# A change to a kernel

A Trainium2 kernel in raw Bass. Each change is traced through the code before it is run; then its result is given, and at the end why.

## The inputs

From the reference program:

~~~python
kernel_name = 'mk_vit_tower_d1_tok_img1024_r4_8304e5'
~~~

The reference program's inputs, by name, type and shape:

~~~text
x: float32 [32, 3, 128, 128]
L0_tok_W: float32 [768, 256]
L0_attn_W_qkv: float32 [256, 3072]
L0_attn_W_out: float32 [1024, 256]
L0_ffn_ln1_g: float32 [256]
L0_ffn_ln1_b: float32 [256]
L0_ffn_ln2_g: float32 [256]
L0_ffn_ln2_b: float32 [256]
L0_ffn_wq: float32 [256, 256]
L0_ffn_bq: float32 [256]
L0_ffn_wk: float32 [256, 256]
L0_ffn_bk: float32 [256]
L0_ffn_wv: float32 [256, 256]
L0_ffn_bv: float32 [256]
L0_ffn_wo: float32 [256, 256]
L0_ffn_bo: float32 [256]
L0_ffn_gate_w: float32 [256, 8]
L0_ffn_gate_b: float32 [8]
L0_ffn_w1: float32 [8, 256, 1024]
L0_ffn_b1: float32 [8, 1024]
L0_ffn_w2: float32 [8, 1024, 256]
L0_ffn_b2: float32 [8, 256]
~~~

## The kernel

This version passes the check below. Parts that the changes do not touch are left out, as marked.

~~~python
from contextlib import ExitStack
import concourse.bass as bass
from concourse import mybir
from concourse.alu_op_type import AluOpType as ALU
F32 = mybir.dt.float32
I32 = mybir.dt.int32
U32 = mybir.dt.uint32
ACT = mybir.ActivationFunctionType
AX_X = mybir.AxisListType.X
P = 128
IMAGES, CHANNELS, IMG, PATCH = 32, 3, 128, 16
GRID = IMG // PATCH
TOKENS = GRID * GRID
HID = 256
KH = HID // P
FEATURES = CHANNELS * PATCH * PATCH
FT = FEATURES // P
GROUP = 4
GROUPS = IMAGES // GROUP
GT = GROUP * TOKENS
# ... lines 21 to 24 left out
HEADS, D1, D2 = 16, 64, 16
PAIRS = HEADS // 2
HD = HEADS * D1
KO = HD // P
EXPERTS, FFN = 8, 1024
KF = FFN // P
# ... lines 31 to 36 left out
class Part:
    PHASES = {"start": "n", "first": "cn", "body": "cfn", "final": "cf", "last": "f"}
    def __init__(self, kind, i=None):
        self.kind = kind
        self.i = i
        phases = self.PHASES[kind]
        at = {"start": -1, "first": 0, "body": None if i is None else i + 1, "final": GROUPS - 1, "last": GROUPS}[kind]
        self.c = at if "c" in phases else None
        self.f = at - 1 if "f" in phases else None
        self.n = at + 1 if "n" in phases else None
class Ring:
# ... lines 48 to 58 left out
    def _before(self, part, b, which):
        start, first, body, final = (self._count(kind, b)[which] for kind in ("start", "first", "body", "final"))
        return {
# ... lines 62 to 65 left out
            "last": start + first + (GROUPS - 2) * body + final,
# ... lines 67 to 70 left out
    def bank(self, part, step):
        return self.banks[self._where(part.kind, step) % 2]
# ... lines 73 to 76 left out
    def wait_full(self, engine, part, step):
        engine.wait_ge(self.full[self._where(part.kind, step) % 2], self._at(part, step, 0, 1))
    def wait_read(self, engine, part, step):
        engine.wait_ge(self.emptied[self._where(part.kind, step) % 2], self._at(part, step, 1, 1))
    def wait_read_in_previous(self, engine, part, step):
        tails = set()
        for kind in {"body": ("first", "body"), "final": ("body",), "last": ("final",)}[part.kind]:
            n = self._where(kind, step)
            tails.add((n % 2, self._count(kind, n % 2)[1] - self._count(kind, n % 2, n + 1)[1]))
# ... lines 86 to 89 left out
    def emptied_of(self, part, step):
        return self.emptied[self._where(part.kind, step) % 2]
def vit_tower(nc, x, tok_w, qkv_w, out_w, ln1_g, ln1_b, ln2_g, ln2_b, wq, bq, wk, bk, wv, bv, wo, bo,
              gate_w, gate_b, w1, b1, w2, b2, out):
    ctx = ExitStack()
    with ctx:
        def sb(name, shape, dt=F32, where=ctx):
            return where.enter_context(nc.sbuf_tensor(name, shape, dt))
        def sem(name):
            return ctx.enter_context(nc.semaphore(name))
# ... lines 100 to 102 left out
        bo_row = sb("bo_row", [P, HID])
        gate_b_row = sb("gate_b_row", [P, EXPERTS])
        columns = sb("columns", [P, ROWS])
# ... lines 106 to 112 stand in the diff
        wait_carrier_pool = sb("wait_carrier_pool", [P, 4])
        iota_expert = sb("iota_expert", [P, EXPERTS])
        iota_tile = sb("iota_tile", [P, SLOT_TILES])
# ... lines 116 to 118 left out
        def column(name, k, rows=slice(0, P)):
            return columns[rows, COLUMNS[name] + k:COLUMNS[name] + k + 1]
        tower = ExitStack()
        images_here = ExitStack()
        image_rows = sb("image_rows", [BANDS, PATCH, IMG], where=images_here)
        patch_rows = sb("patch_rows", [BANDS, GRID, PATCH, PATCH], where=images_here)
        images_here.close()
# ... lines 126 to 132 stand in the diff
        v_w = sb("v_w", [P, KH, HD], where=tower)
        out_w_sb = sb("out_w_sb", [P, KO, HID], where=tower)
# ... lines 135 to 141 stand in the diff
        zT = sb("zT", [P, KH, GT], where=tower)
        h2 = sb("h2", [P, 2, HID], where=tower)
        fprobs = sb("fprobs", [P, 2, PAIRS, 2, TOKENS], where=tower)
# ... lines 145 to 151 stand in the diff
        wo_sb = sb("wo_sb", [P, KH, HID], where=tower)
        gate_w_sb = sb("gate_w_sb", [P, KH, EXPERTS], where=tower)
        u = sb("u", [P, 2, HID], where=tower)
        u_bo = sb("u_bo", [P, 2, HID], where=tower)
        z1 = sb("z1", [P, 2, HID], where=tower)
        z2 = z1
        hnT = sb("hnT", [P, KH, GT], where=tower)
        hn2T = hnT
        fq = sb("fq", [P, KH, GT], where=tower)
        fkT = sb("fkT", [P, KH, GT], where=tower)
        fv_heads = sb("fv_heads", [P, 2, HEADS, 2 * D2], where=tower)
        fprobsT = sb("fprobsT", [P, HEADS, P], where=tower)
        vectors_here = ExitStack()
        vector_rows = sb("vector_rows", [ROWS, P], where=vectors_here)
        vectors_here.close()
        foT = sb("foT", [P, 2, KH, P], where=tower)
        x2 = sb("x2", [P, 2, HID], where=tower)
        small = {}
        for n in ("a", "u", "1", "2"):
            small[n] = (sb(f"stats_{n}", [P, 2, 6], where=tower), sb(f"moments_{n}", [P, 2, 2], where=tower),
                        sb(f"var_eps_{n}", [P, 2], where=tower), sb(f"rstd_{n}", [P, 2], where=tower))
        soft = {}
        for n in ("c", "f"):
            soft[n] = tuple(sb(f"{what}_{n}", [P, GROUP, PAIRS], where=tower) for what in ("max", "sum", "rsum"))
        tower.close()
        experts = ExitStack()
        expert_w = sb("expert_w", [P, EXPERTS, KH * FFN + KF * HID], where=experts)
# ... lines 179 to 202 left out
        turn = Ring(nc, ctx, "turn", [
# ... lines 204 to 206 left out
        proj = Ring(nc, ctx, "proj", [
            ("qk0", "c", 1), ("qk1", "c", 1), ("qk2", "c", 1), ("qk3", "c", 1), ("fqk0", "f", 1), ("fqk1", "f", 1),
            ("fv0", "f", 1), ("fv1", "f", 1), ("qk4", "c", 1), ("qk5", "c", 1), ("qk6", "c", 1), ("qk7", "c", 1), ("v00", "c", 1),
            ("v01", "c", 1), ("v10", "c", 1), ("v11", "c", 1), ("wo0", "f", 1), ("wo1", "f", 1), ("out0", "c", 1),
            ("gate0", "f", 1), ("gate1", "f", 1), ("tok0", "n", 1), ("tok1", "n", 1), ("out1", "c", 1)])
        score = Ring(nc, ctx, "score", [("fs0", "f", 1), ("fs1", "f", 1), ("fs2", "f", 1), ("fs3", "f", 1),
# ... lines 213 to 215 left out
        consts_made = sem("consts_made")
# ... lines 217 to 222 left out
        qkv_sorted = sem("qkv_sorted")
# ... lines 224 to 227 left out
        blocks_zero = sem("blocks_zero")
# ... lines 229 to 237 left out
        fq_heads_ready = sem("fq_heads_ready")
# ... lines 239 to 266 left out
        by_token = features[:, 1:1 + GROUP * FEATURES].rearrange("p (n a) -> p n a", a=FOLD)
        def patches_of(n, half):
            at = n * PATCH * PATCH + 1 - half
            return (features[half * TOKENS:(half + 1) * TOKENS, at:at + PATCH * PATCH],
# ... lines 271 to 276 stand in the diff
            return per_group(FEATURE_LOADS, group, FEATURE_LOADS - FEATURE_LOADS // GROUP)
        block = ctx.enter_context(nc.Block())
        @block.sync
        def _(sync):
            def load_images(g):
                src = x[bass.ds(g * GROUP, GROUP)].rearrange("b c (i r) w -> (b c i) r w", i=GRID)
                sync.dma_start(image_rows[:], src).then_inc(image_landed, 16)
            def load_features(g, channels):
                sync.wait_ge(patch_rows_ready, g + 1)
                for n in channels:
                    for half in range(2):
                        sync.dma_start(*patches_of(n, half)).then_inc(features_landed, 16)
# ... lines 289 to 292 left out
            load_features(0, range((GROUP - 1) * CHANNELS))
            sync.dma_start(out_w_sb[:], out_w.rearrange("(c p) h -> p c h", p=P)).then_inc(out_w_landed, 16)
            def next_group(g):
                sync.wait_ge(image_used, g)
                load_images(g)
                load_features(g, range(GROUP * CHANNELS))
            next_group(1)
            sync.wait_ge(empty_row_made, 2)
            sync.dma_start(slot_rows.rearrange("(s p) h -> p s h", p=P),
                           empty_row[:].unsqueeze(1).broadcast_to([P, SLOT_TILES, KEPT])).then_inc(slots_cleared, 16)
            with sync.Fori(2, GROUPS) as g:
                next_group(g)
            def load_expert(e):
                sync.dma_start(expert_w1[:, e], w1[e].rearrange("(k p) f -> p k f", p=P))\
                    .then_inc(expert_landed[e], 16)
                sync.dma_start(expert_w2[:, e], w2[e].rearrange("(c p) h -> p c h", p=P))\
                    .then_inc(expert_landed[e], 16)
            proj.wait_read(sync, Part("final"), "out1")
            for e in range(EXPERTS - 1):
                load_expert(e)
            for j in range(2):
                proj.wait_read(sync, Part("last"), f"gate{j}")
            sync.wait_ge(normed_kept, TILES)
            def load_slot_tile(s, buffer):
                sync.dma_start(slot_in[:, buffer], slot_rows[bass.ds(s * P, P), :]).then_inc(slot_in_landed[buffer], 16)
            def next_slot_tile(s, buffer):
# ... lines 319 to 325 left out
            load_expert(EXPERTS - 1)
            with sync.Fori(0, (SLOT_TILES - 3) // 2) as pair:
                next_slot_tile(2 * pair, 0)
                next_slot_tile(2 * pair + 1, 1)
            next_slot_tile(SLOT_TILES - 3, 0)
        @block.gpsimd
# ... lines 332 to 338 stand in the diff
            pool.iota(iota_expert[:], pattern=[[1, EXPERTS]], base=0, channel_multiplier=0,
                      allow_small_or_imprecise_dtypes=True)
            pool.iota(iota_tile[:], pattern=[[1, SLOT_TILES]], base=0, channel_multiplier=0,
                      allow_small_or_imprecise_dtypes=True)
            pool.iota(iota_128[:], pattern=[[P, TILES]], base=0, channel_multiplier=0,
                      allow_small_or_imprecise_dtypes=True).then_inc(consts_made, 1)
            pool.wait_ge(consts_made, 1)
            pool.affine_select(out=identity[:], in_=identity[:], compare_op=ALU.not_equal, fill=1.0, base=0,
# ... lines 347 to 357 stand in the diff
            pool.memset(empty_row[:, 2 * HID:], float(NOBODY)).then_inc(empty_row_made, 1)
            pool.memset(fprobsT[:], 0.0)
            pool.memset(fv_heads[:], 0.0).then_inc(fv_heads_zero, 1)
            pool.wait_ge(patch_rows_ready, 1)
            for n in range((GROUP - 1) * CHANNELS, GROUP * CHANNELS):
                for half in range(2):
                    pool.dma_start(*patches_of(n, half)).then_inc(last_image_landed, 16)
            pool.wait_ge(qkv_landed, 32)
# ... lines 366 to 372 stand in the diff
                pool.wait_ge(norm[n]["moments"], per_group(2, group, 2))
                pool.tensor_tensor(var_eps[:], moments[:, :, 1], eps[:], ALU.add).then_inc(norm[n]["var_eps"], 1)
                pool.wait_ge(norm[n]["var_eps"], per_group(1, group, 1))
                pool.tensor_tensor(rstd[:], var_eps[:], minus_half[:], ALU.pow).then_inc(norm[n]["rstd"], 1)
            def scale_probs(n, tile, b, group):
                pool.wait_ge(softmax[n]["rsum"], per_group(GROUP, group, b + 1))
                rows = of_image(tile, b)
                pool.tensor_tensor(rows, rows, soft[n][2][:, b].unsqueeze(2).broadcast_to([P, PAIRS, TOKENS]),
                                   ALU.mult).then_inc(softmax[n]["probs"], 1)
            def bo_to_u(part):
                pool.wait_ge(norm["u"]["out"], per_group(2, part.f, 2))
                for j in range(2):
                    pool.tensor_tensor(u_bo[:, j], u[:, j], bo_row[:], ALU.add).then_inc(u_bo_ready, 1)
            def queries_by_head(part, images):
# ... lines 387 to 400 stand in the diff
                    pool.tensor_tensor(kept_all[:, bass.ds(part.f * 2 + j, 1), HID:2 * HID], h2[:, j:j + 1], x2[:, j:j + 1],
                                       ALU.add)\
# ... lines 403 to 407 left out
            def work(part):
# ... lines 409 to 419 left out
                if c is not None:
                    for b in range(GROUP):
# ... lines 422 to 428 left out
            work(Part("start"))
            for name, src in (("ln1_g", ln1_g), ("ln1_b", ln1_b), ("ln2_g", ln2_g), ("ln2_b", ln2_b),
                              ("bq", bq), ("bk", bk), ("bv", bv)):
                pool.dma_start(vector_rows[COLUMNS[name]:COLUMNS[name] + KH],
                               src.rearrange("(k p) -> k p", p=P)).then_inc(vectors_landed, 16)
# ... lines 434 to 437 left out
            for tile, src in ((wq_sb, wq), (wk_sb, wk), (wv_sb, wv), (wo_sb, wo), (gate_w_sb, gate_w)):
                pool.dma_start(tile[:], src.rearrange("(k p) h -> p k h", p=P)).then_inc(small_w_landed, 16)
# ... lines 440 to 457 left out
            def base(s, buffer, pair):
# ... lines 459 to 463 left out
            def store(s, buffer):
                pool.wait_ge(slot_based, s + 1)
                pool.wait_ge(slot_out_ready, s + 1)
                pool.tensor_tensor(wait_carrier_pool[:, buffer:buffer + 1], eps[:, 0:1], eps[:, 0:1], ALU.add)
# ... lines 468 to 477 left out
            def slot_tile(s, buffer, pair):
                pool.wait_ge(slot_out_stored, 16 * s)
                pool.tensor_tensor(wait_carrier_pool[:, 2 + buffer:3 + buffer], eps[:, 0:1], eps[:, 0:1], ALU.add)
                base(s + 1, 1 - buffer, pair + 1)
# ... lines 482 to 489 left out
        def _(dve):
# ... lines 491 to 497 left out
            def normed(n, dst, src, group):
                dve.wait_ge(norm[n]["rstd"], per_group(1, group, 1))
                for j in range(2):
                    dve.tensor_scalar(dst[:, j], src[:, j], small[n][1][:, j, 0:1], small[n][3][:, j:j + 1],
                                      ALU.subtract, ALU.mult).then_inc(norm[n]["out"], 1)
            def minus_max(n, tile, b, part, step, group):
                score.wait_full(dve, part, step)
                scores = score.bank(part, step)[:].rearrange("p (h t) -> p h t", h=PAIRS)
                dve.tensor_reduce(soft[n][0][:, b], scores, AX_X, ALU.max).then_inc(softmax[n]["max"], 1)
                dve.wait_ge(softmax[n]["max"], per_group(GROUP, group, b + 1))
                dve.tensor_tensor(of_image(tile, b), scores,
                                  soft[n][0][:, b].unsqueeze(2).broadcast_to([P, PAIRS, TOKENS]), ALU.subtract)\
                    .then_inc(score.emptied_of(part, step), 1)
            def row_sums(n, tile, b, group):
                dve.wait_ge(softmax[n]["exp"], per_group(GROUP, group, b + 1))
                dve.tensor_reduce(soft[n][1][:, b], of_image(tile, b), AX_X, ALU.add)\
                    .then_inc(softmax[n]["sum"], 1)
                dve.wait_ge(softmax[n]["sum"], per_group(GROUP, group, b + 1))
                dve.reciprocal(soft[n][2][:, b], soft[n][1][:, b]).then_inc(softmax[n]["rsum"], 1)
            def from_ring(ring, part, step, dst, src):
                ring.wait_full(dve, part, step)
                dve.tensor_copy(dst, src(ring.bank(part, step))).then_inc(ring.emptied_of(part, step), 1)
# ... lines 520 to 527 stand in the diff
                dve.tensor_copy(patch_rows[:], image_rows[:].rearrange("p r (j w) -> p j r w", j=GRID))\
                    .then_inc(patch_rows_ready, 1)
            def qk_out(part, m):
# ... lines 531 to 540 stand in the diff
                dve.tensor_tensor(h2[:, j], proj.bank(part, f"out{j}")[:, 0:HID], h2[:, j], ALU.add)\
                    .then_inc(proj.emptied_of(part, f"out{j}"), 1)
            def work(part):
# ... lines 544 to 562 left out
                if f is not None:
                    proj.wait_full(dve, part, "fqk1")
                    bank = proj.bank(part, "fqk1")
                    dve.tensor_scalar(fq[:, 1], bank[:, 0:GT], column("bq", 1), None, ALU.add)
                    dve.tensor_scalar(fkT[:, 1], bank[:, GT:2 * GT], column("bk", 1), None, ALU.add)\
                        .then_inc(proj.emptied_of(part, "fqk1"), 1)
# ... lines 569 to 602 left out
                if f is not None:
# ... lines 604 to 607 left out
                    ins.then_inc(mix.emptied_of(part, "fo1"), 1)
# ... lines 609 to 611 left out
                if f is not None:
                    for j in range(2):
                        dve.wait_ge(u_bo_ready, per_group(2, f, j + 1))
                        proj.wait_full(dve, part, f"wo{j}")
                        dve.tensor_tensor(x2[:, j], proj.bank(part, f"wo{j}")[:, 0:HID], u_bo[:, j], ALU.add)\
                            .then_inc(proj.emptied_of(part, f"wo{j}"), 1)
# ... lines 618 to 629 left out
                if f is not None:
                    for j in range(2):
                        proj.wait_full(dve, part, f"gate{j}")
                        dve.tensor_tensor(logits_all[:, bass.ds(f * 2 + j, 1)],
                                          proj.bank(part, f"gate{j}")[:, 0:EXPERTS].unsqueeze(1),
                                          gate_b_row[:].unsqueeze(1), ALU.add)\
                            .then_inc(proj.emptied_of(part, f"gate{j}"), 1)
# ... lines 637 to 647 left out
            by_patch(0)
            dve.wait_ge(qkv_landed, 32)
            by_kind = qkv_raw[:].rearrange("p k (m c s) -> p k s m c", m=PAIRS, s=3)
# ... lines 651 to 660 stand in the diff
            dve.wait_ge(rows_landed, 32)
            dve.wait_ge(columns_ready, 1)
            with dve.Fori(0, GROUPS - 2) as i:
                work(Part("body", i))
            work(Part("final"))
            work(Part("last"))
# ... lines 667 to 671 left out
            last = Part("last")
            for j in range(2):
                proj.wait_read(dve, last, f"gate{j}")
            dve.wait_ge(normed_kept, TILES)
            by_tile = [P, TILES, EXPERTS]
            ranks_of = iota_expert[:].unsqueeze(1).broadcast_to(by_tile)
            then(dve.tensor_reduce(r_max[:], logits_all[:], AX_X, ALU.max))
            then(dve.tensor_tensor(r_cand[:], logits_all[:], r_max[:].unsqueeze(2).broadcast_to(by_tile), ALU.is_lt))
            then(dve.scalar_tensor_tensor(r_cand[:], r_cand[:], float(EXPERTS), ranks_of, ALU.mult, ALU.add))
            then(dve.tensor_reduce(r_first[:], r_cand[:], AX_X, ALU.min))
            dve.tensor_tensor(chosen[:].rearrange("p e t -> p t e"), r_first[:].unsqueeze(2).broadcast_to(by_tile),
                              ranks_of, ALU.is_equal).then_inc(chosen_ready, 1)
            dve.wait_ge(ranks_ready, 2)
            ranks = score.banks[0][:, 0:EXPERTS * TILES].rearrange("p (e t) -> p e t", e=EXPERTS)
            totals = score.banks[1][:, 0:EXPERTS * TILES]
            totals_3d = totals.rearrange("p (e t) -> p e t", e=EXPERTS)
            flat = lambda tile: tile[:].rearrange("p e t -> p (e t)")
            then(dve.tensor_tensor_scan(flat(r_incl), ones[:], totals, 0.0, ALU.mult, ALU.add))
            then(dve.tensor_tensor(r_excl[:], r_incl[:], totals_3d, ALU.subtract))
            then(dve.tensor_reduce(r_count[:], totals_3d, AX_X, ALU.add))
            by_expert = [P, EXPERTS, TILES]
            then(dve.tensor_tensor(r_work[:], r_count[:].unsqueeze(2).broadcast_to(by_expert),
                                   iota_128[:].unsqueeze(1).broadcast_to(by_expert), ALU.is_gt))
            then(dve.tensor_reduce(r_tiles[:], r_work[:], AX_X, ALU.add))
            then(dve.tensor_tensor_scan(r_end[:], ones[:, 0:EXPERTS], r_tiles[:], 0.0, ALU.mult, ALU.add))
            then(dve.tensor_tensor(r_shift[:], r_end[:], r_tiles[:], ALU.subtract))
            then(dve.scalar_tensor_tensor(r_shift[:], r_shift[:], float(P), r_excl[:, :, 0], ALU.mult, ALU.subtract))
            then(dve.tensor_tensor(r_work[:], ranks, r_excl[:], ALU.add))
# ... lines 700 to 723 left out
            def midT_half(s):
                dve.wait_ge(midT_full[1], s + 1)
                dve.wait_ge(b1_ready, s + 1)
                for n in range(KF // 2):
                    c = KF // 2 + n
                    ins = dve.tensor_scalar(midT[:, c], score.banks[1][:, n * P:(n + 1) * P], b1_now[:, c:c + 1], 0.0,
                                            ALU.add, ALU.max)
                ins.then_inc(midT_ready[1], 1)
            def rows_out(s, buffer, first=False):
# ... lines 733 to 736 left out
                dve.tensor_tensor(slot_out[:], mix.banks[0][:, 0:HID], slot_base[:, buffer], ALU.add)\
# ... lines 738 to 759 left out
        def _(act):
            def from_ring(ring, part, step, dst, src):
                ring.wait_full(act, part, step)
                act.activation(dst, src(ring.bank(part, step)), ACT.Copy).then_inc(ring.emptied_of(part, step), 1)
            def exps(n, tile, b, part, step, scale):
                score.wait_read(act, part, step)
                act.activation(of_image(tile, b), of_image(tile, b), ACT.Exp, scale=scale).then_inc(softmax[n]["exp"], 1)
# ... lines 767 to 784 stand in the diff
                    for j in range(2):
                        from_ring(turn, part, f"zT{j}", zT[:, :, j * P:(j + 1) * P],
                                  lambda bank: bank[:, 0:HID].rearrange("p (k t) -> p k t", k=KH))
                    qk_out(part, 0)
                    qk_out(part, 2)
                if f is not None:
                    turn.wait_full(act, part, "hnT")
                    for k in range(KH):
                        ins = act.activation(hnT[:, k], turn.bank(part, "hnT")[:, k * GT:(k + 1) * GT], ACT.Identity,
                                             scale=column("ln1_g", k), bias=column("ln1_b", k))
                    ins.then_inc(turn.emptied_of(part, "hnT"), 1)
                    proj.wait_full(act, part, "fqk0")
                    bank = proj.bank(part, "fqk0")
                    act.activation(fq[:, 0], bank[:, 0:GT], ACT.Identity, bias=column("bq", 0))
                    act.activation(fkT[:, 0], bank[:, GT:2 * GT], ACT.Identity, bias=column("bk", 0))\
                        .then_inc(proj.emptied_of(part, "fqk0"), 1)
                    for j in range(2):
                        proj.wait_full(act, part, f"fv{j}")
                        by_pair = proj.bank(part, f"fv{j}")[:, 0:HID].rearrange("p (g s d) -> p g s d", s=2, d=D2)
                        pairs = fv_heads[:, j].rearrange("p (g s) (r d) -> p g s r d", s=2, d=D2)
                        for side in range(2):
                            ins = act.activation(pairs[:, :, side, side], by_pair[:, :, side], ACT.Copy)
                        ins.then_inc(proj.emptied_of(part, f"fv{j}"), 1)
                if c is not None:
                    qk_out(part, 4)
                if f is not None:
                    exps("f", fprobs, 0, part, "fs0", D2 ** -0.5)
                if c is not None:
                    qk_out(part, 6)
                if f is not None:
                    exps("f", fprobs, 1, part, "fs1", D2 ** -0.5)
                if c is not None:
                    from_ring(proj, part, "v00", v_sb[:, 0, 0:512], lambda bank: bank[:])
                if f is not None:
                    even_image_blocks(part, ("fpT00", "fpT01"), fprobsT)
                    exps("f", fprobs, 2, part, "fs2", D2 ** -0.5)
                    exps("f", fprobs, 3, part, "fs3", D2 ** -0.5)
                if c is not None:
                    exps("c", probs, 0, part, "s0", D1 ** -0.5)
                    exps("c", probs, 1, part, "s1", D1 ** -0.5)
                if f is not None:
# ... lines 826 to 829 left out
                    ins.then_inc(mix.emptied_of(part, "fo0"), 1)
# ... lines 831 to 834 left out
                if c is not None:
                    exps("c", probs, 2, part, "s2", D1 ** -0.5)
                    exps("c", probs, 3, part, "s3", D1 ** -0.5)
# ... lines 838 to 841 left out
                if f is not None:
                    turn.wait_full(act, part, "z2T")
                    for k in range(KH):
                        ins = act.activation(hn2T[:, k], turn.bank(part, "z2T")[:, k * GT:(k + 1) * GT], ACT.Identity,
                                             scale=column("ln2_g", k), bias=column("ln2_b", k))
                    ins.then_inc(turn.emptied_of(part, "z2T"), 1)
                if c is not None:
                    if f is not None:
                        act.wait_ge(residual_kept, per_group(2, f, 2))
                    act.activation(h2[:], h1[:], ACT.Copy).then_inc(h1_moved, 1)
# ... lines 852 to 855 left out
                    from_ring(proj, part, "tok0", h1[:, 0], lambda bank: bank[:, 0:HID])
            act.wait_ge(qkv_landed, 32)
            by_kind = qkv_raw[:].rearrange("p k (m c s) -> p k s m c", m=PAIRS, s=3)
# ... lines 859 to 865 stand in the diff
            with act.Fori(0, GROUPS - 2) as i:
                work(Part("body", i))
            work(Part("final"))
            work(Part("last"))
            def mid_half(s):
                act.wait_ge(mid_full[0], s + 1)
                act.activation(mid[:, 0:512], proj.banks[0][:], ACT.Copy).then_inc(mid_ready[0], 1)
            def midT_half(s):
                act.wait_ge(midT_full[0], s + 1)
                act.wait_ge(b1_ready, s + 1)
                for c in range(KF // 2):
                    ins = act.activation(midT[:, c], score.banks[0][:, c * P:(c + 1) * P], ACT.Relu, bias=b1_now[:, c:c + 1])
# ... lines 878 to 884 left out
        def _(pe):
            def group_of(out_ap, pairs):
# ... lines 887 to 892 stand in the diff
                pe.wait_ge(features_landed, features_of(part.n))
                for j in range(2):
# ... lines 895 to 898 left out
            def turn_rows(part, step, rows, ready, count):
                turn.wait_empty(pe, part, step)
                for j in range(2):
                    pe.wait_ge(ready, per_group(2, count, j + 1))
                    for k in range(KH):
                        ins = pe.transpose(turn.bank(part, step)[:, k * GT + j * P:k * GT + (j + 1) * P],
                                           rows[:, j, k * P:(k + 1) * P], identity[:])
                ins.then_inc(turn.full_of(part, step), 1)
            def turn_z(part):
                for j in range(2):
                    pe.wait_ge(norm["a"]["out"], per_group(2, part.c, j + 1))
                    turn.wait_empty(pe, part, f"zT{j}")
                    for k in range(KH):
                        ins = pe.transpose(turn.bank(part, f"zT{j}")[:, k * P:(k + 1) * P], z[:, j, k * P:(k + 1) * P],
                                           identity[:])
                        if (j, k) == (0, 0):
                            ins.then_inc(image_used, 1)
                    ins.then_inc(turn.full_of(part, f"zT{j}"), 1)
            def qk(part, m):
                step = f"qk{m}"
                if m == 0:
                    for j in range(2):
                        turn.wait_read(pe, part, f"zT{j}")
                proj.wait_empty(pe, part, step)
                for s in range(2):
                    ins = group_of(proj.bank(part, step)[:, s * GT:(s + 1) * GT],
                                   [(qk_w[:, k, m, s], zT[:, k]) for k in range(KH)])
                ins.then_inc(proj.full_of(part, step), 1)
            def values(part, j):
                for half in range(2):
                    step = f"v{j}{half}"
                    proj.wait_empty(pe, part, step)
                    for k in range(KH):
                        ins = pe.matmul(proj.bank(part, step)[:], zT[:, k, j * P:(j + 1) * P],
                                        v_w[:, k, half * 512:(half + 1) * 512], start=(k == 0), stop=(k == KH - 1))
                    ins.then_inc(proj.full_of(part, step), 1)
            def scores(part, b):
                if b == 0:
                    proj.wait_read(pe, part, "qk6")
# ... lines 938 to 957 stand in the diff
                for g in range(2):
                    step = f"{'f' if n == 'f' else ''}pT{j}{g}"
                    turn.wait_empty(pe, part, step)
                    for q in range(4):
                        m = 4 * g + q
                        ins = pe.transpose(turn.bank(part, step)[:, q * P:(q + 1) * P],
                                           tile[:, j, m].rearrange("p b t -> p (b t)"), identity[:])
                    ins.then_inc(turn.full_of(part, step), 1)
            def mix_values(part, j):
                for g in range(2):
                    turn.wait_read(pe, part, f"pT{j}{g}")
                    proj.wait_read(pe, part, f"v{j}{g}")
                for g in range(2):
                    step = f"o{j}{g}"
                    mix.wait_empty(pe, part, step)
                    for n in range(8):
                        h = 8 * g + n
                        rows = slice(h % 2 * D1, (h % 2 + 1) * D1)
                        ins = pe.matmul(mix.bank(part, step)[rows, n // 2 * P:(n // 2 + 1) * P],
                                        v_sb[:, j, h * D1:(h + 1) * D1], probsT[:, h], start=True, stop=True)
                    ins.then_inc(mix.full_of(part, step), 1)
            def fmix_values(part, j):
                for g in range(2):
                    turn.wait_read(pe, part, f"fpT{j}{g}")
# ... lines 982 to 984 left out
                for h in range(HEADS):
                    k, at = divmod(h * D2, P)
                    at -= at % (2 * D2)
                    ins = pe.matmul(mix.bank(part, step)[at:at + 2 * D2, k * P:(k + 1) * P], fv_heads[:, j, h],
# ... lines 989 to 1001 left out
            def fqkv(part):
                turn.wait_read(pe, part, "hnT")
# ... lines 1004 to 1014 left out
            def gate(part):
                turn.wait_read(pe, part, "z2T")
# ... lines 1017 to 1021 left out
            def work(part):
# ... lines 1023 to 1084 left out
                if f is not None:
                    gate(part)
                if n is not None:
# ... lines 1088 to 1094 stand in the diff
            first = Part("first")
            work(first)
            for g in range(2):
                turn.wait_read(pe, first, f"pT1{g}")
            pe.wait_ge(vectors_landed, 128)
            pe.transpose(turn.banks[0][:, 0:ROWS], vector_rows[:], identity[0:ROWS, 0:ROWS]).then_inc(columns_turned, 1)
            pe.wait_ge(columns_ready, 1)
            pe.wait_ge(small_w_landed, 80)
            with pe.Fori(0, GROUPS - 2) as i:
                work(Part("body", i))
            work(Part("final"))
            work(Part("last"))
            pe.wait_ge(chosen_ready, 1)
            flat = chosen[:].rearrange("p e t -> p (e t)")
            pe.matmul(score.banks[0][:, 0:EXPERTS * TILES], earlier[:], flat, start=True, stop=True).then_inc(ranks_ready, 1)
            pe.matmul(score.banks[1][:, 0:EXPERTS * TILES], ones[:], flat, start=True, stop=True).then_inc(ranks_ready, 1)
# ... lines 1111 to 1113 left out
            def turn_in(s, buffer, pair):
                pe.wait_ge(slot_in_landed[buffer], (pair + 1) * 16)
                for k in range(KH):
                    ins = pe.transpose(turn.banks[0][:, k * P:(k + 1) * P], slot_in[:, buffer, k * P:(k + 1) * P],
                                       identity[:])
                ins.then_inc(slot_inT_full, 1)
            def up(s, e):
                pe.wait_ge(experts_resident, e + 1)
                pe.wait_ge(slot_inT_ready, s + 1)
                for half in range(2):
                    group_of(proj.banks[half][:],
                             [(slot_inT[:, k], expert_w[:, bass.ds(e, 1), k * FFN + half * 512:k * FFN + (half + 1) * 512])
                              for k in range(KH)]).then_inc(mid_full[half], 1)
            def turn_mid(s):
                for half in range(2):
                    pe.wait_ge(mid_ready[half], s + 1)
                    for n in range(KF // 2):
                        at = (half * KF // 2 + n) * P
                        ins = pe.transpose(score.banks[half][:, n * P:(n + 1) * P], mid[:, at:at + P], identity[:])
                    ins.then_inc(midT_full[half], 1)
            def down(s, e):
                for half in range(2):
                    pe.wait_ge(midT_ready[half], s + 1)
# ... lines 1137 to 1173 left out
~~~

## The check

Each version is built for the chip and then run in the instruction-level simulator with its race detector on. The run must end, and the outputs must be finite and agree with the reference within bounds. A version can fail by a data race, a semaphore race, a deadlock, NaN or inf, wrong values, a read of memory that it has not written, or a refusal by the build. The simulator fills memory that was never written with NaN and refuses most reads of bytes that still belong to an earlier tile. The race detector takes semaphore waits and drains, with what follows from them, as order. Queue order serves between TensorE's matmuls and transposes, except in the row-tile case below; on another engine it does not order a compute instruction's write after an earlier compute instruction's read, whatever the distance. It also counts as data races, when nothing orders them, two engines on one PSUM bank and 32-partition quadrant, reads included; two matmuls from different row tiles of one tiling mode into one bank and quadrant; and two Pool instructions in which different Q7 cores both read or both write the same 16 partitions, the cores being counted from each operand's start partition. A wait on an engine's compute instruction covers its earlier compute instructions. Most reads of SBUF or PSUM bytes last written under another tensor's name are refused, padding included.

## Change 1, to the kernel above

~~~diff
--- before.py
+++ after.py
@@ -106,7 +106,8 @@
         identity = sb("identity", [P, P])
         earlier = sb("earlier", [P, P])
         ones = sb("ones", [P, P])
-        head_mask = sb("head_mask", [P, HEADS // KH])
+        head_of = sb("head_of", [P, HEADS // KH])
+        head_mask = sb("head_mask", [P, HEADS // KH // 2])
         minus_half = sb("minus_half", [P, 2])
         eps = sb("eps", [P, 2])
         wait_carrier = sb("wait_carrier", [P, 1])
@@ -126,7 +127,6 @@
         oT = sb("oT", [P, 2, KO, P], where=tower)
         probs = sb("probs", [P, 2, PAIRS, 2, TOKENS], where=tower)
         features = sb("features", [P, GROUP * FEATURES + 2], where=tower)
-        kT = sb("kT", [P, PAIRS, GT], where=tower)
         v_sb = sb("v_sb", [P, 2, HD], where=tower)
         tok_w_sb = sb("tok_w_sb", [P, FT, HID], where=tower)
         qk_w = sb("qk_w", [P, KH, PAIRS, 2, P], where=tower)
@@ -135,7 +135,7 @@
         raw_here = ExitStack()
         qkv_raw = sb("qkv_raw", [P, KH, 3 * HD], where=raw_here)
         raw_here.close()
-        q_diag = sb("q_diag", [P, PAIRS, GROUP, P], where=tower)
+        qkT = sb("qkT", [P, PAIRS, 2, GT], where=tower)
         probsT = sb("probsT", [P, HEADS, P], where=tower)
         h1 = sb("h1", [P, 2, HID], where=tower)
         z = sb("z", [P, 2, HID], where=tower)
@@ -145,7 +145,7 @@
         empty_here = ExitStack()
         empty_row = sb("empty_row", [P, KEPT], where=empty_here)
         empty_here.close()
-        fq_heads = sb("fq_heads", [P, 2, KH, HEADS // KH, TOKENS], where=tower)
+        fq_heads = sb("fq_heads", [P, GROUP, KH, HEADS // KH // 2, TOKENS], where=tower)
         wq_sb = sb("wq_sb", [P, KH, HID], where=tower)
         wk_sb = sb("wk_sb", [P, KH, HID], where=tower)
         wv_sb = sb("wv_sb", [P, KH, HID], where=tower)
@@ -271,6 +271,9 @@
                     patch_rows[n * GRID:(n + 1) * GRID].rearrange("p j r w -> p j (r w)"))
         def of_image(tile, b):
             return tile[:, b // 2, :, b % 2]
+        def heads_of(tile, step):
+            order = "p (g s m) t -> p g m s t" if step.startswith("f") else "p (g m s) t -> p g m s t"
+            return tile[:].rearrange(order, g=2, m=4)
         def per_group(per, group, done):
             return group * per + done
         def features_of(group):
@@ -332,7 +335,7 @@
         def _(pool):
             pool.memset(identity[:], 0.0)
             pool.memset(earlier[:], 1.0)
-            pool.memset(head_mask[:], 1.0)
+            pool.memset(head_of[:], 1.0)
             pool.memset(minus_half[:], -0.5)
             pool.memset(eps[:], EPS)
             pool.memset(ones[:], 1.0)
@@ -347,11 +350,14 @@
                                pattern=[[-1, P]], channel_multiplier=1)
             pool.affine_select(out=earlier[:], in_=earlier[:], compare_op=ALU.is_gt, fill=0.0, base=0,
                                pattern=[[1, P]], channel_multiplier=-1)
-            pool.affine_select(out=head_mask[:], in_=head_mask[:], compare_op=ALU.is_ge, fill=0.0, base=0,
+            pool.affine_select(out=head_of[:], in_=head_of[:], compare_op=ALU.is_ge, fill=0.0, base=0,
                                pattern=[[-D2, HEADS // KH]], channel_multiplier=1).then_inc(consts_made, 1)
             pool.wait_ge(consts_made, 2)
-            pool.affine_select(out=head_mask[:], in_=head_mask[:], compare_op=ALU.is_ge, fill=0.0, base=D2 - 1,
+            pool.affine_select(out=head_of[:], in_=head_of[:], compare_op=ALU.is_ge, fill=0.0, base=D2 - 1,
                                pattern=[[D2, HEADS // KH]], channel_multiplier=-1).then_inc(consts_made, 1)
+            pool.wait_ge(consts_made, 3)
+            pool.tensor_tensor(head_mask[:], head_of[:, 0:HEADS // KH // 2], head_of[:, HEADS // KH // 2:], ALU.add)\
+                .then_inc(consts_made, 1)
             pool.iota(kept_all[:, :, 2 * HID], pattern=[[P, TILES]], base=0, channel_multiplier=1,
                       allow_small_or_imprecise_dtypes=True)
             pool.memset(empty_row[:, 0:2 * HID], 0.0).then_inc(empty_row_made, 1)
@@ -366,7 +372,6 @@
             by_kind = qkv_raw[:].rearrange("p k (m c s) -> p k s m c", m=PAIRS, s=3)
             pool.tensor_copy(v_w[:, 1].rearrange("p (m c) -> p m c", m=PAIRS), by_kind[:, 1, 2]).then_inc(qkv_sorted, 1)
             pool.wait_ge(qkv_sorted, 3)
-            pool.memset(q_diag[:, PAIRS // 2:], 0.0)
             pool.memset(probsT[:], 0.0).then_inc(blocks_zero, 1)
             def root(n, group):
                 _, moments, var_eps, rstd = small[n]
@@ -387,14 +392,12 @@
                 for m in range(KH):
                     proj.wait_read(pool, part, f"fqk{m}")
                 for b in images:
-                    if b >= 2:
-                        score.wait_full(pool, part, f"fs{b - 2}")
                     for m in range(KH):
-                        pool.tensor_tensor(
-                            fq_heads[:, b % 2, m],
-                            fq[:, m, b * TOKENS:(b + 1) * TOKENS].unsqueeze(1).broadcast_to([P, HEADS // KH, TOKENS]),
-                            head_mask[:].unsqueeze(2).broadcast_to([P, HEADS // KH, TOKENS]),
-                            ALU.mult).then_inc(fq_heads_ready, 1)
+                        by_head = [P, HEADS // KH // 2, TOKENS]
+                        pool.tensor_tensor(fq_heads[:, b, m],
+                                           fq[:, m, b * TOKENS:(b + 1) * TOKENS].unsqueeze(1).broadcast_to(by_head),
+                                           head_mask[:].unsqueeze(2).broadcast_to(by_head),
+                                           ALU.mult).then_inc(fq_heads_ready, 1)
             def keep_residual(part):
                 for j in range(2):
                     proj.wait_read(pool, part, f"wo{j}")
@@ -520,8 +523,8 @@
             def odd_image_blocks(part, steps, dst):
                 for g, step in enumerate(steps):
                     turn.wait_full(dve, part, step)
-                    src = turn.bank(part, step)[TOKENS:P].rearrange("p (h t) -> p h t", h=8)
-                    dve.tensor_copy(dst[TOKENS:P, 8 * g:8 * g + 8, TOKENS:P], src)\
+                    dve.tensor_copy(heads_of(dst, step)[TOKENS:P, g, :, :, TOKENS:P],
+                                    turn.bank(part, step)[TOKENS:P].rearrange("p (m s t) -> p m s t", m=4, s=2))\
                         .then_inc(turn.emptied_of(part, step), 1)
             def by_patch(g):
                 dve.wait_ge(image_landed, 16 * (g + 1))
@@ -531,10 +534,7 @@
                 step = f"qk{m}"
                 proj.wait_full(dve, part, step)
                 bank = proj.bank(part, step)
-                for half in range(2):
-                    rows = slice(half * D1, (half + 1) * D1)
-                    dve.tensor_copy(q_diag[rows, m, :, rows], bank[rows, 0:GT].rearrange("p (b t) -> p b t", b=GROUP))
-                dve.tensor_copy(kT[:, m], bank[:, GT:2 * GT]).then_inc(proj.emptied_of(part, step), 1)
+                dve.tensor_copy(qkT[:, m].rearrange("p s t -> p (s t)"), bank[:]).then_inc(proj.emptied_of(part, step), 1)
             def h2_out(part, j):
                 proj.wait_full(dve, part, f"out{j}")
                 dve.wait_ge(h1_moved, per_group(1, part.c, 1))
@@ -651,10 +651,8 @@
             for s in range(2):
                 dve.tensor_copy(qk_w[:, 0, :, s], by_kind[:, 0, s])
             dve.tensor_copy(v_w[:, 0].rearrange("p (m c) -> p m c", m=PAIRS), by_kind[:, 0, 2]).then_inc(qkv_sorted, 1)
-            dve.wait_ge(qkv_sorted, 3)
-            dve.memset(q_diag[:, 0:PAIRS // 2], 0.0).then_inc(blocks_zero, 1)
             work(Part("start"))
-            dve.wait_ge(blocks_zero, 2)
+            dve.wait_ge(blocks_zero, 1)
             work(Part("first"))
             dve.wait_ge(columns_turned, 1)
             dve.tensor_copy(columns[:], turn.banks[0][:, 0:ROWS]).then_inc(columns_ready, 1)
@@ -767,18 +765,15 @@
             def even_image_blocks(part, steps, dst):
                 for g, step in enumerate(steps):
                     turn.wait_full(act, part, step)
-                    src = turn.bank(part, step)[0:TOKENS].rearrange("p (h t) -> p h t", h=8)
-                    act.activation(dst[0:TOKENS, 8 * g:8 * g + 8, 0:TOKENS], src, ACT.Copy)\
+                    act.activation(heads_of(dst, step)[0:TOKENS, g, :, :, 0:TOKENS],
+                                   turn.bank(part, step)[0:TOKENS].rearrange("p (m s t) -> p m s t", m=4, s=2), ACT.Copy)\
                         .then_inc(turn.emptied_of(part, step), 1)
             def qk_out(part, m):
                 step = f"qk{m}"
                 proj.wait_full(act, part, step)
                 bank = proj.bank(part, step)
-                for half in range(2):
-                    rows = slice(half * D1, (half + 1) * D1)
-                    act.activation(q_diag[rows, m, :, rows],
-                                   bank[rows, 0:GT].rearrange("p (b t) -> p b t", b=GROUP), ACT.Copy)
-                act.activation(kT[:, m], bank[:, GT:2 * GT], ACT.Copy).then_inc(proj.emptied_of(part, step), 1)
+                act.activation(qkT[:, m].rearrange("p s t -> p (s t)"), bank[:], ACT.Copy)\
+                    .then_inc(proj.emptied_of(part, step), 1)
             def work(part):
                 c, f, n = part.c, part.f, part.n
                 if c is not None:
@@ -859,7 +854,7 @@
             act.activation(qk_w[:, 1, :, 0], by_kind[:, 1, 0], ACT.Copy)
             act.activation(qk_w[:, 1, :, 1], by_kind[:, 1, 1], ACT.Copy).then_inc(qkv_sorted, 1)
             work(Part("start"))
-            act.wait_ge(blocks_zero, 2)
+            act.wait_ge(blocks_zero, 1)
             work(Part("first"))
             act.wait_ge(columns_ready, 1)
             act.wait_ge(fv_heads_zero, 1)
@@ -887,6 +882,8 @@
                 for n, (lhsT, rhs) in enumerate(pairs):
                     ins = pe.matmul(out_ap, lhsT, rhs, start=(n == 0), stop=(n == len(pairs) - 1))
                 return ins
+            def carry_wait(bank):
+                pe.matmul(bank[0:32, 0:2], identity[:, 0:32], identity[:, 0:2], start=True, stop=True)
             def tokens(part):
                 if part.kind == "start":
                     pe.wait_ge(last_image_landed, FEATURE_LOADS // GROUP)
@@ -938,20 +935,24 @@
                     proj.wait_read(pe, part, "qk7")
                 step = f"s{b}"
                 score.wait_empty(pe, part, step)
+                carry_wait(score.bank(part, step))
                 for m in range(PAIRS):
-                    ins = pe.matmul(score.bank(part, step)[:, m * TOKENS:(m + 1) * TOKENS], q_diag[:, m, b],
-                                    kT[:, m, b * TOKENS:(b + 1) * TOKENS], start=True, stop=True)
+                    for rows in (slice(0, D1), slice(D1, 2 * D1)):
+                        ins = pe.matmul(score.bank(part, step)[rows, m * TOKENS:(m + 1) * TOKENS],
+                                        qkT[rows, m, 0, b * TOKENS:(b + 1) * TOKENS],
+                                        qkT[rows, m, 1, b * TOKENS:(b + 1) * TOKENS], start=True, stop=True)
                 ins.then_inc(score.full_of(part, step), 1)
             def fscores(part, b):
                 pe.wait_ge(fq_heads_ready, per_group(GROUP * KH, part.f, KH * (b + 1)))
                 step = f"fs{b}"
                 score.wait_empty(pe, part, step)
+                carry_wait(score.bank(part, step))
                 for m in range(KH):
-                    for g in range(PAIRS // KH):
-                        at = (m * PAIRS // KH + g) * TOKENS
-                        ins = pe.matmul(score.bank(part, step)[:, at:at + TOKENS],
-                                        fq_heads[:, b % 2, m, 2 * g:2 * g + 2].rearrange("p h t -> p (h t)"),
-                                        fkT[:, m, b * TOKENS:(b + 1) * TOKENS], start=True, stop=True)
+                    for r in range(PAIRS // KH):
+                        at = (m * PAIRS // KH + r) * TOKENS
+                        for rows in (slice(0, P // 2), slice(P // 2, P)):
+                            ins = pe.matmul(score.bank(part, step)[rows, at:at + TOKENS], fq_heads[rows, b, m, r],
+                                            fkT[rows, m, b * TOKENS:(b + 1) * TOKENS], start=True, stop=True)
                 ins.then_inc(score.full_of(part, step), 1)
             def turn_probs(part, n, tile, j, group):
                 pe.wait_ge(softmax[n]["probs"], per_group(GROUP, group, 2 * j + 2))
@@ -1088,7 +1089,7 @@
                     tokens(part)
                 if c is not None:
                     out_proj(part, 1)
-            pe.wait_ge(consts_made, 3)
+            pe.wait_ge(consts_made, 4)
             pe.wait_ge(tok_w_landed, 16)
             work(Part("start"))
             pe.wait_ge(qkv_sorted, 3)
~~~

### Trace

1. Diff in order.
- Constants: `head_of` [P,8] is new, `head_mask` becomes [P,4].
- `kT` (8·256·4 = 8192 B per partition) leaves the tower. `q_diag` becomes `qkT` [P,8,2,256].
- `fq_heads` becomes [P,4,2,4,64]. `heads_of` is a new view helper.
- Pool constants: a fourth `consts_made` increment is added, and the `q_diag` memset is removed.
- `queries_by_head`: a `score.wait_full` is removed and the index is now `b`.
- DVE and ACT: new block copies and `qk_out`. `blocks_zero` waits go from 2 to 1, and DVE's memset and its wait go.
- PE: `carry_wait` is new, `scores` and `fscores` use 64-row tiles, and the `consts_made` wait is 4.

2. Constants. `head_of[p,h]` is 1 when 0 <= p-16h <= 15. Adding columns 0:4 and 4:8 gives `head_mask[p,r]` = head r for p < 64 and head r+4 for p >= 64. Increments run iota 1, selects 2 and 3, add 4. `pool.wait_ge(consts_made, 3)` precedes the add. The later Pool read of `head_mask` follows `proj.wait_read(pool, part, f"fqk{m}")`, which descends from PE after `pe.wait_ge(consts_made, 4)`. That read is ordered.

3. `blocks_zero`. One increment remains, on the `probsT` memset after `pool.wait_ge(qkv_sorted, 3)`. DVE and ACT wait for 1. The printed lines agree; whether an omitted line waits for 2 cannot be seen.

4. `qkT` over `qkv_raw`. `qkv_raw` is 2·3072·4 = 24576 B; `qkT` 16384 plus `probsT` 8192 is 24576, the same cover. Could `qkT` be written while `qkv_raw` is still being read? `qk_out` waits for the full bank, and PE issues `qk` only after `pe.wait_ge(qkv_sorted, 3)`, which counts one final increment from each of the three sorters. The overlay is safe.

5. Coarse scores. For m = 0, rows 0:64 give head 0 into partitions 0:64, columns 0:64; rows 64:128 give head 1 into partitions 64:128. For m = 7 the columns are 448:512. Is this two row tiles in one bank and quadrant? Row tile 0 writes quadrants 0 and 1, row tile 64 writes quadrants 2 and 3, so no quadrant is shared. `carry_wait` writes partitions 0:32 with K = 128 starting at row 0, and the following matmul there also starts at row 0 and overwrites with `start=True`. Matmuls complete in program order (the Trainium skill, the TensorE page), so the increment on the last one covers both halves.

6. Fine scores. Column block 4m+r holds head 8m+r in the lower half and 8m+4+r in the upper. After the transpose, step g has columns (q, s, t), with head 8g+4s+q. The view "p (g s m) t -> p g m s t" places exactly that. The coarse head is 8g+2q+s, matching "(g m s)". Both copies have shapes [64,4,2,64], with three free dimensions; fp32 PSUM reads on ACT and DVE are legal.

7. `fq_heads` reuse. The removed wait protected `b % 2` slots; there are now four slots, so none repeats inside a part. Across parts, slot 0 of part i+1 is written after `fqk` is read, so after PE's `fqkv(i+1)`, queued behind `fscores(i)`. Counts stay 8 per group, KH·(b+1). The size is 2048 elements before and after, so the `empty_row` overlay still begins at the same tensor. The removed wait leaves no gap here.

8. The tower layout. Removing `kT` shifts everything allocated after it down by 8192 B, and `expert_w` is allocated after `tower.close()`, so it starts at the tower base. Does anything live in the last part now fall under an early expert load? Offsets from the base before the change:
- `oT` 8192; `probs` 16384; `features` (3074·4 = 12296) 28680; `kT` 36872.
- `v_sb` 45064; `tok_w_sb` 51208; `qk_w` 67592; `v_w` 75784; `out_w_sb` 83976.
- `q_diag` 100360; `probsT` 108552; `h1` 110600; `z` 112648; `zT` 114696.

So `h2` began at 114696, or up to a few dozen bytes more with alignment.

9. The expert side. One expert is (2·1024 + 8·256)·4 = 16384 B. `for e in range(EXPERTS - 1): load_expert(e)` writes experts 0 to 6, bytes 0 to 114688. Before the change this ended just below `h2`, so only buffers finished with the coarse path were overwritten.

10. After the change `zT` ends at 106504, `h2` is about 106504 to 108552, and `fprobs` about 108552 to 116744. Expert 6 covers 98304 to 114688, so it covers all of `h2` and most of `fprobs`. Within it, the `w2` piece (assumed after the `w1` piece, as the size expression orders them) is 106496 to 114688.

11. Is the load held until those are finished? Its only gate is `proj.wait_read(sync, Part("final"), "out1")`, met by DVE's `h2_out(final, 1)`, the very instruction that writes `h2[:, 1]`. The waits for `gate{j}` of `Part("last")` and `normed_kept` stand after the loop over experts 0 to 6.

12. Is the data used afterwards? `Part("last")` has f = GROUPS-1. Pool's `keep_residual` reads `h2[:, j:j + 1]` after `wo{j}` of that part, with no wait on an expert. DVE writes `fprobs` in `minus_max("f", ...)`, ACT rewrites it in `exps`, and PE transposes it. None of these lies behind the final `out1` read in a way that stops the DMA, and no printed line orders the DMA after them. The `expert_w` DMA therefore races with last-part accesses to `h2` and `fprobs`.

13. Could allocation padding save it? The margin needed is about 8 KiB; alignment supplies tens of bytes. Space itself shrinks, so there is no capacity refusal.

14. Weighing. The arithmetic, masks, row tiles and semaphore counts hold. The fault is the 8192 B shift that puts `h2` and `fprobs` under experts 0 to 6 while the last part still uses them. Missing order exists on every schedule. A refused read under a foreign name, or wrong values, depends on when expert 6 lands, so it ranks second. The forecast is a data race between sync's expert load and the last part's accesses.

Verdict before the run: it fails with a data race (chance of passing: 4 in 100).

### Result

The version failed with a data race.

~~~text
RaceCondition: Single-core race (core 0)
WRITE(expert_w) without proper synchronization with prior op READ(h2) which is DVE instruction #665, but this WRITE is only synchronized with DVE instructions through #659. The current op is SDMA packets on HWDGE queue of SP (qSPDynamicHW) engines 0,1,2,3,4,5,6,7,8,9,10,11,12,13,14,15 (#212 on engine 0).
Prior Instruction I-1267 : DVE TensorScalarPtr wait:S[norm_u_rstd]>=8 out=[dt.float32@u_set:[[512, 128], [1, 256]]] in=[dt.float32@h2_set:[[512, 128], [1, 256]], dt.float32@moments_u_set:[[4, 128], [1, 1]], dt.float32@rstd_u_set:[[2, 128], [1, 1]]] op0=AluOpType.subtract reverse0=False op1=AluOpType.mult reverse1=False apply_transpose=False is_tensor_scalar_addr=False is_scalar_tensor_tensor=False is_tensor_tensor_scan=False negate_second_output=False  update:S[norm_u_out]++1
Current Instruction I-161 :  SP DMACopy out=[dt.float32@expert_w_set+26624:[[32768, 128], [256, 8], [1, 256]]] in=[dt.float32@in_L0_ffn_w2_set+1572864:[[256, 128], [32768, 8], [1, 256]]] queue=qSPDynamicHW mode=Copy oob_is_err=True cce_op=AluOpType.bypass single_packet=False ant_dge_precooked=True  update:S[expert_landed6]+=16
~~~

## Trying a fix

Steps 8 to 12 found it: `expert_w+26624` starts expert 6's `w2` piece, byte 106496, and instruction #665 is `normed` reading shifted `h2`. A repair must put `h2` past byte 114688 again; 8192 reserved bytes before `h2` do so for every later tensor and keep the early load.

~~~diff
--- before.py
+++ after.py
@@ -141,4 +141,5 @@
         z = sb("z", [P, 2, HID], where=tower)
         zT = sb("zT", [P, KH, GT], where=tower)
+        sb("expert_reach", [P, PAIRS, GT], where=tower)
         h2 = sb("h2", [P, 2, HID], where=tower)
         fprobs = sb("fprobs", [P, 2, PAIRS, 2, TOKENS], where=tower)
~~~

The reserve of 8·256·4 = 8192 bytes returns `h2`, `fprobs` and all later tower tensors to their earlier offsets from the tower base, so experts 0 to 6 end below `h2`. The tensors moved lower belong to the coarse path, finished at the load's gate. The space total exceeds the passing version's only by the few bytes of `head_of`. A second fault in the last part or the expert phase could still show, but seems unlikely. Chance of passing: 90 in 100.

The patched version passed the check.

The run confirms the overlap as the cause: with `h2` back above expert 6's end, the same check passes (not run on a chip). The patch cures the fault and adds no wait. It gives up the 8192 B that dropping `kT` had freed in the tower. Moving expert 6's load directly after the `gate{j}` and `normed_kept` waits is likely another place to mend; it was not run. So the "must" before the run was too strict: a repair may move `h2` or give expert 6's load a later gate.

## Why change 1 failed

The deciding rule is the check's: a DMA's write to bytes that an engine read earlier, under whatever tensor name, must be ordered after that read by semaphore waits or drains. The DMA page of the Trainium skill says that DMA engines do not wait on semaphores: a wait is made by the issuing sequencer before dispatch, here on sync's queue. Before the change nothing but placement protected `h2` from experts 0 to 6: by step 8's count it lay 8 B, or with alignment a few dozen more, above expert 6's end. A chip could overwrite live `h2`; whether timing would hit is not run.

The trace in hindsight. The forecast was right, and by the real cause. Steps 8 to 11 decided it.

Step 12 named Pool's `h2` read and the `fprobs` accesses. The reported pair is DVE's read of `h2` for `u`, which it did not list.

The message's offset settles step 10's assumption that `w2` follows `w1`. The `fprobs` overlap (108552 to 114688) was not reported, so a race there is inferred; the patched version lacks the overlap, since `fprobs` again starts at 116744 or slightly above.

Step 3 left omitted waits open; the patched version's pass shows that none of them blocks the run.

To carry over. When a change removes, resizes or moves a buffer in a region that a later allocation overlays, recompute the offsets of every buffer after it. For each one that the overlay's early writes now reach, check that the write's gate follows its last access.
